# Row sums of squares moved into PSUM, and part of the dense output normalisation split between ScalarE and VectorE

A Trainium2 kernel in raw Bass, reviewed for correctness before it was run.

## The reference

~~~python
import numpy as np
import jax
import jax.numpy as jnp
def _softmax(x, axis=-1):
    return jax.nn.softmax(x, axis=axis)
def _gelu(x):
    return jax.nn.gelu(x, approximate=True)
def _silu(x):
    return jax.nn.silu(x)
def _sigmoid(x):
    return jax.nn.sigmoid(x)
def _layernorm(x, axis=-1, eps=1e-05):
    m = jnp.mean(x, axis=axis, keepdims=True)
    v = jnp.var(x, axis=axis, keepdims=True)
    return (x - m) / jnp.sqrt(v + eps)
def _scatter_add(tgt, idx, src, axis=0):
    return tgt.at[idx].add(src)
def _segment_sum(src, seg, n):
    return jax.ops.segment_sum(src, seg, n)
kernel_name = 'mk_gnn_preln_d1_gnn_r64_00b106'
def setup_inputs(seed: int=0):
    np.random.seed(seed)
    _w = jnp.asarray
    def _rec_inputs():
        import jax
        import jax.numpy as jnp
        _gk = jax.random.key(seed)
        x = -0.0003713 + 1 * jax.random.normal(jax.random.fold_in(_gk, 1), (100000, 128), jnp.float32)
        src = jax.random.randint(jax.random.fold_in(_gk, 2), (25000,), 0, 100000, jnp.int32)
        dst = jnp.minimum((100000 * jax.random.uniform(jax.random.fold_in(_gk, 3), (25000,)) ** 2.0).astype(jnp.int32), 99999)
        _o = jnp.argsort(dst, stable=True)
        src = src[_o]
        dst = dst[_o]
        return (x, src, dst)
    x, src, dst = _rec_inputs()
    def _L0_gnn_setup():
        import jax, jax.numpy as jnp
        import numpy as np
        N = 100000
        E = 15625
        D_IN = 128
        D_OUT = 128
        key = jax.random.key(seed)
        ks = jax.random.split(key, 6)
        ego_embedding = jax.random.normal(ks[0], (N, D_IN), dtype=jnp.float32)
        norm = jax.random.uniform(ks[1], (N, 1), dtype=jnp.float32)
        src = jax.random.randint(ks[2], (E,), 0, N, dtype=jnp.int32)
        dst = jax.random.randint(ks[3], (E,), 0, N, dtype=jnp.int32)
        s = 1.0 / np.sqrt(D_IN)
        W1 = jax.random.uniform(ks[4], (D_IN, D_OUT), dtype=jnp.float32, minval=-s, maxval=s)
        W2 = jax.random.uniform(ks[5], (D_IN, D_OUT), dtype=jnp.float32, minval=-s, maxval=s)
        return {'ego_embedding': ego_embedding, 'norm': norm, 'src': src, 'dst': dst, 'W1': W1, 'W2': W2}
    _L0_gnn_all = _L0_gnn_setup()
    _L0_gnn_in = {k: v for k, v in _L0_gnn_all.items() if k in ('W1', 'W2')}
    del _L0_gnn_all
    return {'x': x, 'src': src, 'dst': dst, 'L0_gnn_W1': _L0_gnn_in['W1'], 'L0_gnn_W2': _L0_gnn_in['W2']}
def reference(x, src, dst, L0_gnn_W1, L0_gnn_W2):
    import jax
    import jax.numpy as jnp
    def _L0_gnn_ref(ego_embedding, norm, src, dst, W1, W2):
        import jax, jax.numpy as jnp
        import numpy as np
        N = 100000
        E = 15625
        D_IN = 128
        D_OUT = 128
        h_src = ego_embedding[src]
        h_dst = ego_embedding[dst]
        msg = h_src @ W1 + h_src * h_dst @ W2
        msg = msg * (norm[src] * norm[dst])
        h_N = jax.ops.segment_sum(msg, dst, num_segments=N)
        h_N = h_N + ego_embedding @ W1
        h = jnp.where(h_N >= 0, h_N, 0.2 * h_N)
        nrm = jnp.sqrt(jnp.sum(h * h, axis=1, keepdims=True))
        h = h / jnp.maximum(nrm, 1e-12)
        return h
    deg = jnp.maximum(jax.ops.segment_sum(jnp.ones(dst.shape, jnp.float32), dst, num_segments=100000), 1.0)
    deg_isqrt = deg ** (-0.5)
    h = jnp.maximum(_layernorm(x, axis=-1), 0.0)
    x = x + _L0_gnn_ref(h, deg_isqrt[:, None], src, dst, L0_gnn_W1, L0_gnn_W2)
    return x
_drawn_inputs = setup_inputs
def setup_inputs(seed=0):
    import zlib
    import numpy as np
    out = dict(_drawn_inputs(seed))
    spreads = {}
    factors = {'L0_gnn_W2': 3.703}
    for name, (base, spread) in spreads.items():
        noise = np.random.default_rng([zlib.crc32(name.encode()), seed]).standard_normal(out[name].shape)
        drawn = base * np.exp(spread * noise) if base else spread * noise
        out[name] = jnp.asarray(drawn.astype(out[name].dtype))
    for name, factor in factors.items():
        out[name] = (out[name] * factor).astype(out[name].dtype)
    return out
~~~

## The kernel before

This version passed the check below.

Parts that the change does not touch are left out, as marked.

~~~python
from contextlib import ExitStack
import numpy as np
import concourse.bass as bass
from concourse import mybir
ALU = mybir.AluOpType
ACT = mybir.ActivationFunctionType
AX = mybir.AxisListType
F32 = mybir.dt.float32
F16 = mybir.dt.float16
BF16 = mybir.dt.bfloat16
I32 = mybir.dt.int32
P = 128
D = 128
EPS = 1e-5
NORM_MIN = 1e-12
SLOPE = 0.2
TD = 16
TE = 4
TS = TD + 2 * TE
NQ = TD // 4
BUFS = 4
XBUFS = 12
UN = 12
class Step:
    def __init__(self, blk, r):
        self.blk, self.r = blk, r
    def __call__(self, d=0):
        return self.blk * UN + (self.r + d)
    def buf(self, d=0, n=BUFS):
        return (self.r + d) % n
    def dma(self, d=0, per=1, n=BUFS):
        return (self.blk * (UN // n) + ((self.r + d) // n + 1)) * (16 * per)
def gnn_preln_kernel(nc, x, src, dst, W1, W2, out):
    N = x.shape[0]
    E = src.shape[0]
    CH = P * TD
    STEPS = -(-N // CH)
    G = STEPS * TE
    assert G * P >= E and D == x.shape[1]
    LASTP = (N - (STEPS - 1) * CH) // TD
    assert (STEPS - 1) * CH + LASTP * TD == N
    Q = G // 2
    QW = 2 * P
    QF = E // QW
    QR = E - QF * QW
    assert QF == Q - 1 and 0 < QR < QW
    RW = G
    RL = E - (P - 1) * RW
    assert 0 < RL <= RW and 2 * RW + TE <= 512
    BEYOND = 1 << 17
    assert N < BEYOND
    PAD = float(1 << 20)
    AHEAD = 5
    LOOPS = (STEPS - 1 - AHEAD) // UN
    srcd = nc.dram_tensor("src_rows", [Q, QW], F32).ap()
    nfd = nc.dram_tensor("same_segment", [Q, QW], BF16).ap()
    GP = G * P
    CW = 4 * P
    padded = nc.dram_tensor("padded_edges", [2, GP], I32).ap()
    sdst = nc.dram_tensor("sorted_dst", [GP + 2, 1], I32).ap()
    ssrc = nc.dram_tensor("sorted_src", [GP + 2, 1], I32).ap()
    flagd = nc.dram_tensor("late_flag", [1, 1], I32).ap()
    lated = nc.dram_tensor("edge_rows", [Q * P, 2 * D], F32).ap()
    with ExitStack() as ctx:
        def sb(name, shape, dt=F32):
            return ctx.enter_context(nc.sbuf_tensor(name, shape, dt))
        def sem(name):
            return ctx.enter_context(nc.semaphore(name))
        def sems(name, n=BUFS):
            return [sem(f"{name}{i}") for i in range(n)]
        ident = sb("ident", [P, P])
# ... lines 72 to 75 left out
        ones = sb("ones", [1, 1])
        xin = sb("xin", [P, BUFS, TD * D])
        ybuf = sb("ybuf", [P, BUFS, TD * D])
        xo = sb("xo", [P, 2, TD * D])
        ct = sb("ct", [P, 2, 4 * D])
        xs = sb("xs", [P, XBUFS, TE, D])
        xd = sb("xd", [P, XBUFS, TE, D])
        srow = sb("srow", [P, BUFS, TE * P])
        ge = sb("ge", [P, 2, 2, TE * P], F16)
        first = sb("first", [P, 1])
        ftab = sb("ftab", [P, 2, RW], F16)
        fcar = sb("fcar", [P, 1], F16)
        fcarf = sb("fcarf", [P, 1])
        s4 = sb("s4", [P, Q, 2])
        cnt = sb("cnt", [P, TE])
        deg = sb("deg", [P, TE])
        same = sb("same", [P, BUFS, TE * P], BF16)
        hs = sb("hs", [P, 2, TE, D])
        hd = sb("hd", [P, 2, TE, D])
        hdt = sb("hdt", [P, 2, TE * P])
        agg = sb("agg", [P, 2, TE * P])
        prod = sb("prod", [P, 2, TE * P])
        msg = sb("msg", [P, 2, TE * D])
        ye = sb("ye", [P, BUFS, TE * D])
        oe = sb("oe", [P, BUFS, TE, D])
        bst = sb("bst", [P, 2, TS * 3])
        mean = bst[:, :, 1::3]
        m2 = bst[:, :, 2::3]
        guard = sb("guard", [P, BUFS, TD + TE])
        sd = sb("sd", [P, 2 * TE])
        rs = sb("rs", [P, 2, 2 * TE])
        scs = sb("scs", [P, 2, 2 * TE])
        bia = sb("bia", [P, 2, 2 * TE])
        ss = sb("ss", [P, BUFS, TD + TE])
        d2 = sb("d2", [P, TD + 3 * TE])
        dd = sb("dd", [P, TD + 3 * TE])
        rd = sb("rd", [P, TD + 3 * TE])
        junk = sb("junk", [P, TD + TE, D], BF16)
        cjk = sb("cjk", [P, TE, RW], BF16)
        idx = sb("idx", [P, STEPS, 3, 2, 2], I32)
        idl = sb("idl", [P, Q, 2], I32)
        nd = sb("nd", [P, Q, 2])
        stage = sb("stage", [P, XBUFS, 2 * TE], I32)
        sstage = sb("sstage", [P, BUFS, TE], I32)
        lstage = sb("lstage", [P, 2, 2], I32)
        nf16 = sb("nf16", [Q, QW], BF16)
        rowi = sb("rowi", [Q, 2], I32)
        lim = sb("lim", [Q, 1])
        endc = sb("endc", [Q, 7])
        flr = sb("flr", [Q, 1])
        fli = sb("fli", [1, 1], I32)
        ucol = sb("ucol", [Q, 1])
        umax = sb("umax", [1, 1])
        ufli = sb("ufli", [1, 1], I32)
        lrow = sb("lrow", [P, 2, 2 * D])
        nat = xo[0:Q, 1, 0:5 * QW].bitcast(I32).rearrange("q (a w) -> q a w", a=5)
        natf = xo[0:Q, 0, :].rearrange("q (a w) -> q a w", a=8)
        df, nf, nl, cloc, fsm, flf, onesq, ioq = (ye[0:Q, k // 2, k % 2 * QW:(k % 2 + 1) * QW] for k in range(8))
        rows = ybuf[0:1, 0, 0:9 * P].rearrange("o (r p) -> o r p", r=9)
        iotai = oe[:, 0, :, :].rearrange("p t f -> p (t f)")[:, 0:QW].bitcast(I32)
        fdp = xo[:, 1, 5 * QW:5 * QW + 2 * RW].bitcast(I32).rearrange("p (a w) -> p a w", a=2)
        fdd = xo[:, 1, 5 * QW + 2 * RW:5 * QW + 3 * RW].bitcast(I32)
        masks = xin[:, 0, :].rearrange("p (k w) -> p k w", k=4)
        crow, crowf, cjunk, cio = (xin[:, 1, k * CW:(k + 1) * CW] for k in range(4))
        cioi = xin[:, 2, 0:CW].bitcast(I32)
        crowi = crow.bitcast(I32)
        place = xin[:, 2, CW:CW + 1].bitcast(I32)
        placek = xin[:, 2, CW + 1:CW + 5]
        tie = xin[:, 2, CW + 5:CW + 9]
        guardi = xin[0:1, 2, CW + 9:CW + 10].bitcast(I32)
        thr, dcf, cacc, rank = (xin[:, 2, 3 * P * 2 + k * G:3 * P * 2 + (k + 1) * G] for k in range(4))
        ecol = xin[:, 3, 0:3 * G].bitcast(I32).rearrange("p (g c) -> p g c", c=3)
        estage = xin[:, 3, 3 * G:3 * G + 6].bitcast(I32).rearrange("p (b c) -> p b c", b=2)
        pt = ctx.enter_context(nc.psum_tensor("pt", [P, 2, 512], F32))
        pu = ctx.enter_context(nc.psum_tensor("pu", [P, 2, 512], F32))
        pe_s = ctx.enter_context(nc.psum_tensor("pe_s", [P, 512], F32))
        pe_d = ctx.enter_context(nc.psum_tensor("pe_d", [P, 512], F32))
        pe_m = ctx.enter_context(nc.psum_tensor("pe_m", [P, 512], F32))
        pe_x = ctx.enter_context(nc.psum_tensor("pe_x", [P, 512], F32))
        turned = [pt[:, 0, :], pt[:, 1, :], pu[:, 0, :], pu[:, 1, :], pe_s[:], pe_d[:], pe_m[:], pe_x[:]]
        s_filled = sem("s_filled")
        s_nat = sem("s_nat")
        s_w = sem("s_w")
        s_zero = sem("s_zero")
        s_ident = sem("s_ident")
        s_iota = sem("s_iota")
        s_const = sem("s_const")
        s_ch = sem("s_ch")
        s_endc = sem("s_endc")
        s_carryrow = sem("s_carryrow")
        s_late = sem("s_late")
        s_ends = sem("s_ends")
        s_carry = sem("s_carry")
        s_firstc = sem("s_firstc")
        s_firsts = sem("s_firsts")
        s_totalrow = sem("s_totalrow")
        s_totals = sem("s_totals")
        s_natf = sem("s_natf")
        s_turn = sem("s_turn")
        s_idx = sem("s_idx")
        s_nfd = sem("s_nfd")
        s_fd = sem("s_fd")
        s_ftab = sem("s_ftab")
        s_flag = sem("s_flag")
# ... lines 180 to 209 left out
        sstaged = sem("sstaged")
        bn_done = sem("bn_done")
        edge_bn_done = sem("edge_bn_done")
        sd_ready = sem("sd_ready")
        rs_chain = sem("rs_chain")
        affine_ready = sem("affine_ready")
        relu_done = sem("relu_done")
        et_done = sem("et_done")
        hdt_done = sem("hdt_done")
        scan_done = sem("scan_done")
        prod_done = sem("prod_done")
        em_done = sem("em_done")
        msg_done = sem("msg_done")
        ye_done = sem("ye_done")
        t_done = sem("t_done")
        t_evac = sem("t_evac")
        m_done = sem("m_done")
        u_evac = sem("u_evac")
        y_done = sem("y_done")
        ss_done = sem("ss_done")
        d2_ready = sem("d2_ready")
        dd_ready = sem("dd_ready")
        rd_ready = sem("rd_ready")
        f_done = sem("f_done")
        late_got = sems("late_got", 2)
        late_put = sem("late_put")
        lstaged = sem("lstaged")
        def steps(eng, do, last):
            for i in range(UN):
                do(Step(0, i), i)
            with eng.Fori(1, LOOPS) as blk:
                for r in range(UN):
                    do(Step(blk, r), None)
            for i in range(LOOPS * UN, last + 1):
                do(Step(LOOPS, i - LOOPS * UN), i)
        def has(i, d):
            return i is None or 0 <= i + d < STEPS
        def whole(n):
            return [(0, n // 16 * 16), (n // 16 * 16, n)] if n % 16 else [(0, n)]
        def chunk(t, s, i, d):
            if i is not None and i + d == STEPS - 1:
                return t[(STEPS - 1) * CH:N, :].rearrange("(p t) f -> p (t f)", t=TD), whole(LASTP)
            return t[bass.ds(s(d) * CH, CH), :].rearrange("(p t) f -> p (t f)", t=TD), whole(P)
        def more(i, d):
            return 16 * (len(whole(LASTP)) - 1) if i is not None and i + d == STEPS - 1 else 0
        block = ctx.enter_context(nc.Block())
        @block.sync
        def _(sp):
            sp.dma_start(w1[:], W1).then_inc(s_w, 16)
            sp.dma_start(w2[:], W2).then_inc(s_w, 16)
            sp.wait_ge(s_filled, 1)
            flat = lambda t, a, b, q: t[a:b].rearrange("(q w) -> q w", q=q)
            for row, shift in ((0, 0), (2, 1), (3, None)):
                rows_of = flat(src, 0, QF * QW, QF) if shift is None else flat(dst, shift, QF * QW + shift, QF)
                for lo, hi in whole(QF):
                    sp.dma_start(nat[lo:hi, row, :], rows_of[lo:hi]).then_inc(s_nat, 16)
            sp.dma_start(nat[1:QF, 1, :], flat(dst, QW - 1, QF * QW - 1, QF - 1)).then_inc(s_nat, 16)
            sp.dma_start(nat[0:1, 1, 1:QW], flat(dst, 0, QW - 1, 1)).then_inc(s_nat, 16)
# ... lines 268 to 290 left out
            def do(s, i):
                if has(i, 0):
                    if has(i, -4):
                        sp.wait_ge(f_done, s(-3))
                    src_rows, parts = chunk(x, s, i, 0)
                    for half, loaded in enumerate((x_loaded, x_loaded2)):
                        f = slice(half * TD * D // 2, (half + 1) * TD * D // 2)
                        for lo, hi in parts:
                            sp.dma_start(xin[lo:hi, s.buf(), f], src_rows[lo:hi, f]).then_inc(loaded[s.buf()], 16)
                    sp.dma_start(
                        same[:, s.buf(), :],
# ... lines 302 to 307 left out
                if has(i, -4):
                    sp.wait_ge(f_done, s(-3))
                    dst_rows, parts = chunk(out, s, i, -4)
                    for lo, hi in parts:
                        sp.dma_start(dst_rows[lo:hi], xo[lo:hi, s.buf(-4, 2), :]).then_inc(out_stored[s.buf(-4)], 16)
                    sp.dma_start(lated[bass.ds(s(-4) * (2 * P), 2 * P), :].rearrange("(h p) w -> p h w", h=2),
                                 oe[:, s.buf(-4), :, :].rearrange("p (h t) f -> p h (t f)", h=2)
                                 ).then_inc(late_stored[s.buf(-4)], 16)
            steps(sp, do, STEPS + 3)
            for b in range(BUFS):
                n = len(range(b, STEPS, BUFS))
                sp.wait_ge(out_stored[b], 16 * n + (more(STEPS - 1, 0) if b == (STEPS - 1) % BUFS else 0))
                sp.wait_ge(late_stored[b], 16 * n)
        @block.gpsimd
        def _(pool):
# ... lines 323 to 330 left out
            with pool.If(unsorted > 0):
                pool.wait_ge(u_begin, 1)
                for a, row in enumerate((0, 3)):
                    pool.dma_start(padded[a].rearrange("(q w) -> q w", q=Q), nat[:, row, :]).then_inc(u_pad, 16)
                pool.iota(cioi, pattern=[[1, CW]], base=0, channel_multiplier=0)
                pool.iota(place, pattern=[[0, 1]], base=0, channel_multiplier=1)
# ... lines 337 to 403 left out
            def gather_rows(s, i, d):
                b = s.buf(d, XBUFS)
                if has(i, d - XBUFS):
                    pool.wait_ge(relu_done, s(d - XBUFS + 1))
                    pool.wait_ge(f_done, s(d - XBUFS + 1))
                after = d - XBUFS + 1
                if has(i, after):
# ... lines 411 to 424 left out
            def do(s, i):
                if has(i, AHEAD):
                    gather_rows(s, i, AHEAD)
                if has(i, -3):
                    b = s.buf(-3)
                    pool.wait_ge(f_done, s(-2))
                    pool.wait_ge(out_stored[b], s.dma(-3) + more(i, -3))
                    if has(i, -4):
# ... lines 433 to 441 left out
            for b in range(BUFS):
                n = len(range(b, STEPS, BUFS))
                pool.wait_ge(scattered[b], 16 * TE * n)
                pool.wait_ge(out_stored[b], 16 * n + (more(STEPS - 1, 0) if b == (STEPS - 1) % BUFS else 0))
                pool.wait_ge(late_stored[b], 16 * n)
            pool.wait_ge(s_flag, 16)
# ... lines 448 to 471 left out
        def _(dve):
# ... lines 473 to 492 left out
            dve.wait_ge(s_ident, 1)
            dve.tensor_scalar(nident[:], ident[:], -1.0, None, ALU.mult).then_inc(s_const, 1)
            dve.wait_ge(s_nat, 16 * (6 + 3 * len(whole(QF))))
            dve.scalar_tensor_tensor(flf, nat[:, 1, :], 0.0, nat[:, 0, :], ALU.add, ALU.is_gt, accum_out=ucol[:]
# ... lines 497 to 525 left out
            with dve.If(unsorted > 0):
# ... lines 527 to 545 left out
                with dve.Fori(0, GP // CW) as c:
# ... lines 547 to 555 left out
                    for k in range(4):
                        dve.wait_ge(u_ch, c * each + (before + 1 + G + k))
                        dve.scalar_tensor_tensor(cjunk, crowf, dcf[:, bass.ds(c * 4 + k, 1)], masks[:, k, :],
                                                 ALU.is_equal, ALU.mult, accum_out=tie[:, k:k + 1]).then_inc(u_ch, 1)
                    dve.wait_ge(u_ch, c * each + (before + 1 + G + 4))
                    dve.tensor_tensor(rank, rank, cacc, ALU.add).then_inc(u_ch, 1)
                    dve.wait_ge(u_ch, c * each + (before + 2 + G + 4))
                    dve.tensor_tensor(rank[:, bass.ds(c * 4, 4)], rank[:, bass.ds(c * 4, 4)], tie, ALU.add
                                      ).then_inc(u_ch, 1)
                dve.wait_ge(u_ch, GP // CW * each + before)
                dve.tensor_scalar(ecol[:, :, 0], rank, 1.0, None, ALU.add).then_inc(u_rank, 1)
                dve.wait_ge(u_rank, 1)
                dve.wait_ge(u_back, 96)
# ... lines 569 to 581 left out
            chain(dve.tensor_tensor_scan(rows[0:1, 3, 0:Q], rows[0:1, 1, 0:Q], rows[0:1, 0, 0:Q], 0.0,
                                         ALU.mult, ALU.add))
            dve.tensor_tensor(rows[0:1, 4, 1:Q], rows[0:1, 2, 1:Q], rows[0:1, 3, 0:Q - 1], ALU.mult).then_inc(s_carryrow, 1)
            dve.wait_ge(s_carry, 1)
            chain(dve.tensor_copy(flr[:], pe_d[0:Q, 0:1]))
            chain(dve.scalar_tensor_tensor(natf[:, 7, :], fsm, flr[:, 0:1], cloc, ALU.mult, ALU.add))
            chain(dve.tensor_scalar(fsm, nl, -1.0, 1.0, ALU.mult, ALU.add))
            chain(dve.tensor_tensor(flf, fsm, natf[:, 7, :], ALU.mult))
            chain(dve.tensor_tensor_scan(cloc[:, ::-1], nl[:, ::-1], flf[:, ::-1], 0.0, ALU.mult, ALU.add))
            dve.tensor_copy(endc[:, 5:6], cloc[:, 0:1])
            dve.tensor_scalar(endc[:, 6:7], cloc[:, 0:1], 0.0, None, ALU.is_equal).then_inc(s_firstc, 1)
# ... lines 593 to 597 left out
            dve.tensor_tensor_scan(rows[0:1, 8, Q - 1::-1], rows[0:1, 7, Q - 1::-1], rows[0:1, 6, Q - 1::-1], 0.0,
                                   ALU.mult, ALU.add).then_inc(s_totalrow, 1)
            dve.wait_ge(s_totals, 1)
            chain(dve.tensor_copy(flr[:], pe_d[0:Q, 0:1]))
            dve.scalar_tensor_tensor(natf[:, 7, :], fsm, flr[:, 0:1], cloc, ALU.mult, ALU.add
                                     ).then_inc(s_natf, 1)
            for h in range(2):
                dve.tensor_copy(idl[:, :, h], turned[3][:, h * P:h * P + Q])
                dve.tensor_scalar(s4[:, :, h], turned[0][:, h * P:h * P + Q], 0.25, None, ALU.mult)
            dve.wait_ge(s_turn, 2)
            for h in range(2):
# ... lines 609 to 613 left out
            chain(dve.memset(first[0:1, :], -1.0))
            dve.tensor_scalar(cjk[:, 0, :], fdp[:, 1, :], first[:, 0:1], None, ALU.is_equal, ALU.add, accum_out=fcarf[:])
            chain(dve.tensor_tensor(fdd, fdp[:, 0, :], fdp[:, 1, :], ALU.subtract))
            dve.tensor_copy(fcar[:], fcarf[:])
            dve.tensor_scalar(fdp[:, 0, :], fdd, 7, None, ALU.logical_shift_right)
            chain(dve.tensor_scalar(fdp[:, 1, :], fdd, 127, None, ALU.bitwise_and))
            dve.tensor_scalar(ftab[:, 0, :], fdp[:, 0, :], 32.0, None, ALU.mult)
            dve.tensor_scalar(ftab[:, 1, :], fdp[:, 1, :], 0.25, None, ALU.mult).then_inc(s_ftab, 1)
            ndf = nd[:].rearrange("p q h -> p (q h)")
            s4f = s4[:].rearrange("p q h -> p (q h)")
# ... lines 624 to 631 left out
            def count_one(s, d, half, k):
                if k == 0:
                    dve.wait_ge(lk_done, s(d) * 2 + (half + 1))
                one = dve.tensor_scalar(cjk[:, half * 2 + k, :], pe_x[:, k * RW:(k + 1) * RW],
                                        s4f[:, bass.ds(s(d) * TE + (half * 2 + k), 1)], None,
                                        ALU.is_equal, ALU.add, accum_out=cnt[:, half * 2 + k:half * 2 + k + 1])
                if k == 1:
                    one.then_inc(cnt_done, 1)
            def degrees(s, d):
                dve.wait_ge(cnt_done, s(d) * 2 + 2)
                dve.scalar_tensor_tensor(deg[:], cnt[:], 1.0, pe_x[:, 2 * RW:2 * RW + TE], ALU.max, ALU.add
                                         ).then_inc(dg_chain, 1)
                dve.wait_ge(dg_chain, s(d + 1))
                dve.tensor_tensor(d2[:, TD + TE:TD + 2 * TE], deg[:], ndf[:, bass.ds(s(d) * TE, TE)], ALU.mult
                                  ).then_inc(dg_done, 1)
            for d in range(2):
# ... lines 648 to 656 left out
            dve.wait_ge(dd_ready, 1)
            dve.reciprocal(rd[:], dd[:]).then_inc(rd_ready, 1)
            degrees(Step(0, 0), 1)
            def row_pair(s, d, at, rows):
                return dve.bn_stats(bst[:, s.buf(d, 2), at * 3:(at + 2) * 3], rows)
            def stats_dense(s, d, first, last, i=None):
# ... lines 663 to 665 left out
                for t in range(first, last, 2):
                    if t == TD // 2:
                        dve.wait_ge(x_loaded2[b], s.dma(d) + more(i, d))
                    pair = row_pair(s, d, t, xin[:, b, t * D:(t + 2) * D].rearrange("p (r f) -> p f r", r=2))
                if last == TD:
                    pair.then_inc(bn_done, 1)
            def stats_edges(s, d, k):
                e = s.buf(d, XBUFS)
                at = k % 2 * 2
                if k == 0:
                    dve.wait_ge(xs_got[e], s.dma(d, TE, XBUFS))
                if k == 2:
                    dve.wait_ge(xd_got[e], s.dma(d, TE, XBUFS))
                rows_in = (xs, xd)[k // 2]
                pair = row_pair(s, d, TD + 2 * k, rows_in[:, e, at:at + 2, :].rearrange("p r f -> p f r"))
                if k == 3:
                    pair.then_inc(edge_bn_done, 1)
            def stats_guard(s, d):
                dve.wait_ge(bn_done, s(d + 1))
                dve.tensor_scalar(guard[:, s.buf(d), 0:TD], m2[:, s.buf(d, 2), 0:TD], NORM_MIN * NORM_MIN / D,
                                  EPS * NORM_MIN * NORM_MIN, ALU.mult, ALU.add)
            def out_edges(s, first, last):
                b, e = s.buf(-2), s.buf(-2, XBUFS)
                for t in range(first, last):
                    dve.scalar_tensor_tensor(oe[:, b, t, :], ye[:, b, t * D:(t + 1) * D], rd[:, TD + t:TD + t + 1],
                                             xd[:, e, t, :], ALU.mult, ALU.add)
            def out_dense(s, first, last):
                b = s.buf(-2)
                for t in range(first, last):
                    f = slice(t * D, (t + 1) * D)
                    row = dve.scalar_tensor_tensor(xo[:, s.buf(-2, 2), f], ybuf[:, b, f], rd[:, t:t + 1],
                                                   xin[:, b, f], ALU.mult, ALU.add)
                if last == TD:
                    row.then_inc(f_done, 1)
            def leaky_quarter(s, q):
                yq = ybuf[:, s.buf(-1), q * 512:(q + 1) * 512]
                done = dve.scalar_tensor_tensor(yq, yq, SLOPE, yq, ALU.mult, ALU.max)
                if q == 3:
                    done.then_inc(y_done, 1)
            stats_dense(Step(0, 0), 0, 0, TD, 0)
            for k in range(4):
                stats_edges(Step(0, 0), 0, k)
            stats_guard(Step(0, 0), 0)
            def do(s, i):
                if has(i, -1):
                    b, h, hp = s.buf(-1), s.buf(-1, 2), s.buf(-2, 2)
                    dve.wait_ge(et_done, s())
                    dve.wait_ge(same_loaded[b], s.dma(-1))
                    if has(i, -3):
                        dve.wait_ge(em_done, s(-2))
                    if i == 1:
                        start = 0.0
                    else:
                        dve.wait_ge(scan_done, s(-1))
                        start = agg[:, hp, TE * P - 1:TE * P]
                    dve.tensor_tensor_scan(agg[:, h, :], same[:, b, :], pe_s[:], start, ALU.mult, ALU.add
                                           ).then_inc(scan_done, 1)
                if has(i, 0):
# ... lines 724 to 728 left out
                if has(i, -1):
                    hh = s.buf(-1, 2)
                    dve.wait_ge(scan_done, s())
                    dve.wait_ge(hdt_done, s())
                    dve.tensor_tensor(prod[:, hh, :], agg[:, hh, :], hdt[:, hh, :], ALU.mult).then_inc(prod_done, 1)
                if has(i, 0):
                    dve.wait_ge(rs_chain, s() * 2 + 1)
                    dve.wait_ge(rd_ready, s(1))
                    dve.tensor_tensor(scs[:, h, :], rs[:, h, :], rd[:, TD + TE:TD + 3 * TE], ALU.mult).then_inc(rs_chain, 1)
                    dve.wait_ge(rs_chain, s() * 2 + 2)
                    dve.scalar_tensor_tensor(bia[:, h, :], mean[:, h, TD:TS], -1.0, scs[:, h, :], ALU.mult, ALU.mult
                                             ).then_inc(affine_ready, 1)
                if has(i, -1):
# ... lines 742 to 749 left out
                if has(i, -2):
                    dve.wait_ge(ss_done, s(-1))
                    dve.tensor_tensor(d2[:, 0:TD + TE], ss[:, s.buf(-2), :], guard[:, s.buf(-2), :], ALU.max
                                      ).then_inc(d2_ready, 1)
                if has(i, 1):
# ... lines 755 to 765 left out
                dve.wait_ge(dd_ready, s(2))
                dve.reciprocal(rd[:], dd[:]).then_inc(rd_ready, 1)
                if has(i, 1):
                    stats_guard(s, 1)
                if has(i, -2):
                    dve.wait_ge(rd_ready, s(2))
                    if has(i, -6):
                        dve.wait_ge(scattered[s.buf(-2)], s.dma(-6, TE))
                        dve.wait_ge(late_stored[s.buf(-2)], s.dma(-6))
                    if has(i, -4):
                        dve.wait_ge(out_stored[s.buf(-4)], s.dma(-4))
                for k in range(4):
                    if has(i, -2):
                        if k < 2:
                            out_edges(s, k * 2, k * 2 + 2)
                        else:
                            out_dense(s, k * 2 - 4, k * 2 - 2)
                    if has(i, 1):
                        stats_edges(s, 1, k)
                for k in range(2):
                    if has(i, -2):
                        out_dense(s, 4 + 3 * k, 7 + 3 * k)
                    if has(i, 2):
                        count_one(s, 2, 1, k)
                if has(i, -2):
                    out_dense(s, 10, 13)
                if has(i, 2):
                    degrees(s, 2)
                if has(i, -2):
                    out_dense(s, 13, TD)
                if has(i, 3):
                    row_masks(s, 3)
                if has(i, -1):
                    mb = msg[:, s.buf(-1, 2), :]
                    dve.wait_ge(msg_done, s())
                    dve.scalar_tensor_tensor(ye[:, s.buf(-1), :], mb, SLOPE, mb, ALU.mult, ALU.max
                                             ).then_inc(ye_done, 1)
            steps(dve, do, STEPS + 1)
        @block.scalar
        def _(act):
            act.wait_ge(dg_done, 1)
            act.activation(dd[:], d2[:], ACT.Sqrt).then_inc(dd_ready, 1)
            def do(s, i):
                def relu_quarter(q):
                    act.wait_ge(t_done, s() * NQ + (q + 1))
                    if q >= 2 or has(i, -1):
                        act.wait_ge(m_done, s() * NQ + (q - 1))
                    act.activation(ct[:, q % 2, :], pt[:, q % 2, :], ACT.Relu).then_inc(t_evac, 1)
                def copy_quarter(q):
                    act.wait_ge(m_done, s() * NQ + (q + 1))
                    act.copy(ybuf[:, s.buf(), q * 512:(q + 1) * 512], pu[:, q % 2, :]).then_inc(u_evac, 1)
                def relu_rows(to, rows, scale, bias):
                    for t in range(TE):
                        last = act.activation(to[:, t, :], rows[:, t, :], ACT.Relu, bias=bias[:, t:t + 1],
                                              scale=scale[:, t:t + 1])
                    return last
                def squares(d, first, last):
                    b = s.buf(d)
                    for t in range(first, last):
                        act.activation(junk[:, t, :], ybuf[:, b, t * D:(t + 1) * D], ACT.Square,
                                       accum_out=ss[:, b, t:t + 1])
                if has(i, 0):
                    act.wait_ge(edge_bn_done, s(1))
                    if has(i, -1):
                        act.wait_ge(affine_ready, s())
                    act.activation(sd[:], m2[:, s.buf(0, 2), TD:TS], ACT.Sqrt, scale=1.0 / D, bias=eps[:, 0:1]
                                   ).then_inc(sd_ready, 1)
                if has(i, -1):
# ... lines 834 to 846 left out
                if has(i, 0):
                    if has(i, -4):
                        act.wait_ge(f_done, s(-3))
                    copy_quarter(0)
                if has(i, -2):
                    b = s.buf(-2)
                    act.wait_ge(ye_done, s(-1))
                    for t in range(TE):
                        last = act.activation(junk[:, TD + t, :], ye[:, b, t * D:(t + 1) * D], ACT.Square,
                                              accum_out=ss[:, b, TD + t:TD + t + 1])
                    last.then_inc(ss_done, 1)
                if has(i, 0):
                    relu_quarter(2)
                    e, h = s.buf(0, XBUFS), s.buf(0, 2)
                    act.wait_ge(affine_ready, s(1))
                    if has(i, -2):
                        act.wait_ge(et_done, s(-1))
                    relu_rows(hs[:, h], xs[:, e], scs[:, h], bia[:, h, 0:TE])
                    copy_quarter(1)
                    relu_quarter(3)
                if has(i, -2):
                    act.wait_ge(d2_ready, s(-1))
                if has(i, 1):
                    act.wait_ge(dg_done, s(2))
                act.wait_ge(rd_ready, s(1))
                act.activation(dd[:], d2[:], ACT.Sqrt).then_inc(dd_ready, 1)
                if has(i, 0):
                    relu_rows(hd[:, h], xd[:, e], scs[:, h, TE:2 * TE], bia[:, h, TE:2 * TE]).then_inc(relu_done, 1)
                if has(i, -1):
                    act.wait_ge(em_done, s())
                    if has(i, -3):
                        act.wait_ge(ye_done, s(-2))
                    act.copy(msg[:, s.buf(-1, 2), :], pe_m[:]).then_inc(msg_done, 1)
                    act.wait_ge(y_done, s())
                    squares(-1, 0, 3)
                if has(i, 0):
                    copy_quarter(2)
                if has(i, -1):
                    squares(-1, 3, 5)
                if has(i, 0):
                    copy_quarter(3)
                if has(i, -1):
                    squares(-1, 5, 10)
            steps(act, do, STEPS + 1)
        @block.tensor
        def _(pe):
            pe.wait_ge(s_const, 1)
            pe.wait_ge(s_unsorted, 1)
            pe.matmul(pe_x[0:1, 0:Q], ucol[:, 0:1], ident[0:Q, 0:Q], start=True, stop=True).then_inc(s_urow, 1)
            pe.wait_ge(s_endc, 1)
            for a, row in enumerate((0, 1, 3, 4)):
                for h in range(2):
                    last = pe.transpose(turned[a][:, h * P:h * P + Q], natf[:, row, h * P:(h + 1) * P], ident[0:Q, 0:Q])
            last.then_inc(s_turn, 1)
            for k, c in enumerate((0, 1, 2, 4)):
# ... lines 902 to 918 left out
            def lookup(s, d, half, i=None):
# ... lines 920 to 926 left out
                for k in range(2):
                    edges = slice((half * 2 + k) * P, (half * 2 + k + 1) * P)
                    for part in range(2):
                        last = pe.matmul(pe_x[:, k * RW:(k + 1) * RW], ge[:, h, 0, edges], ftab[:, part, :],
                                         start=part == 0, stop=part == 1)
                if half:
                    for k in range(TE):
                        last = pe.matmul(pe_x[:, 2 * RW + k:2 * RW + k + 1], ge[:, h, 1, k * P:(k + 1) * P], fcar[:],
                                         start=True, stop=True)
                last.then_inc(lk_done, 1)
# ... lines 937 to 939 left out
            def do(s, i):
                def turn_quarter(q):
                    if q >= 2 or has(i, -1):
                        pe.wait_ge(t_evac, s() * NQ + (q - 1))
                    for t in range(4):
                        f = slice(t * D, (t + 1) * D)
                        col = q * 4 + t
                        pe.matmul(pt[:, q % 2, f], xin[:, s.buf(), col * D:(col + 1) * D], ident[:],
                                  is_transpose=True, start=True, stop=False)
                        last = pe.matmul(pt[:, q % 2, f], mean[:, s.buf(0, 2), col:col + 1].to_broadcast([P, D]),
                                         nident[:], start=False, stop=True)
                    last.then_inc(t_done, 1)
                def mul_quarter(q):
# ... lines 953 to 955 left out
                    for t in range(4):
                        f = slice(t * D, (t + 1) * D)
                        last = pe.matmul(pu[:, q % 2, f], ct[:, q % 2, f], w1[:], start=True, stop=True)
                    last.then_inc(m_done, 1)
# ... lines 960 to 970 left out
                if has(i, -1):
# ... lines 972 to 976 left out
                    for t in range(TE):
                        f = slice(t * D, (t + 1) * D)
                        pe.matmul(pe_m[:, f], hdt[:, h, f], w1[:], start=True, stop=False)
                        pe.matmul(pe_m[:, f], agg[:, h, f], w1[:], start=False, stop=False)
# ... lines 981 to 984 left out
                if has(i, 0):
# ... lines 986 to 992 left out
                    for t in range(TE):
                        f = slice(t * D, (t + 1) * D)
                        pe.transpose(pe_s[:, f], hs[:, h, t, :], ident[:])
                        last = pe.transpose(pe_d[:, f], hd[:, h, t, :], ident[:])
                    last.then_inc(et_done, 1)
            steps(pe, do, STEPS)
def kernel(**inputs):
# ... lines 1000 to 1003 left out
    for name in ("x", "src", "dst", "L0_gnn_W1", "L0_gnn_W2"):
        a = np.ascontiguousarray(inputs[name])
        arrays[f"in_{name}"] = a
        args.append(nc.dram_tensor(f"in_{name}", a.shape, mybir.dt.from_np(a.dtype), kind="ExternalInput").ap())
    out = nc.dram_tensor("out", arrays["in_x"].shape, F32, kind="ExternalOutput").ap()
# ... lines 1009 to 1012 left out
~~~

## The change

The change takes work off VectorE in the output stage. Of each step's 16 dense rows, the last `NZ = 4` are now scaled in place by ScalarE with `ACT.Copy` and a per-partition `rd` scale. VectorE then finishes them with one 512-column add of `xin`, handed over through the new semaphore `z_done`. The sums of squares `ss` move from SBUF to unused columns of the PSUM tensor `pe_x`, so ScalarE's accumulator outputs go to the memory it sits closer to.

~~~diff
--- before.py
+++ after.py
@@ -16,8 +16,9 @@
 SLOPE = 0.2
 TD = 16
 TE = 4
 TS = TD + 2 * TE
+NZ = 4
 NQ = TD // 4
 BUFS = 4
 XBUFS = 12
 UN = 12
@@ -105,9 +106,8 @@
         sd = sb("sd", [P, 2 * TE])
         rs = sb("rs", [P, 2, 2 * TE])
         scs = sb("scs", [P, 2, 2 * TE])
         bia = sb("bia", [P, 2, 2 * TE])
-        ss = sb("ss", [P, BUFS, TD + TE])
         d2 = sb("d2", [P, TD + 3 * TE])
         dd = sb("dd", [P, TD + 3 * TE])
         rd = sb("rd", [P, TD + 3 * TE])
         junk = sb("junk", [P, TD + TE, D], BF16)
@@ -151,8 +151,9 @@
         pe_s = ctx.enter_context(nc.psum_tensor("pe_s", [P, 512], F32))
         pe_d = ctx.enter_context(nc.psum_tensor("pe_d", [P, 512], F32))
         pe_m = ctx.enter_context(nc.psum_tensor("pe_m", [P, 512], F32))
         pe_x = ctx.enter_context(nc.psum_tensor("pe_x", [P, 512], F32))
+        ss = pe_x[:, 400:400 + BUFS * (TD + TE)].rearrange("p (b t) -> p b t", b=BUFS)
         turned = [pt[:, 0, :], pt[:, 1, :], pu[:, 0, :], pu[:, 1, :], pe_s[:], pe_d[:], pe_m[:], pe_x[:]]
         s_filled = sem("s_filled")
         s_nat = sem("s_nat")
         s_w = sem("s_w")
@@ -230,8 +231,9 @@
         d2_ready = sem("d2_ready")
         dd_ready = sem("dd_ready")
         rd_ready = sem("rd_ready")
         f_done = sem("f_done")
+        z_done = sem("z_done")
         late_got = sems("late_got", 2)
         late_put = sem("late_put")
         lstaged = sem("lstaged")
         def steps(eng, do, last):
@@ -692,12 +694,10 @@
             def out_dense(s, first, last):
                 b = s.buf(-2)
                 for t in range(first, last):
                     f = slice(t * D, (t + 1) * D)
-                    row = dve.scalar_tensor_tensor(xo[:, s.buf(-2, 2), f], ybuf[:, b, f], rd[:, t:t + 1],
-                                                   xin[:, b, f], ALU.mult, ALU.add)
-                if last == TD:
-                    row.then_inc(f_done, 1)
+                    dve.scalar_tensor_tensor(xo[:, s.buf(-2, 2), f], ybuf[:, b, f], rd[:, t:t + 1],
+                                             xin[:, b, f], ALU.mult, ALU.add)
             def leaky_quarter(s, q):
                 yq = ybuf[:, s.buf(-1), q * 512:(q + 1) * 512]
                 done = dve.scalar_tensor_tensor(yq, yq, SLOPE, yq, ALU.mult, ALU.max)
                 if q == 3:
@@ -787,13 +787,15 @@
                         out_dense(s, 4 + 3 * k, 7 + 3 * k)
                     if has(i, 2):
                         count_one(s, 2, 1, k)
                 if has(i, -2):
-                    out_dense(s, 10, 13)
+                    out_dense(s, 10, TD - NZ)
                 if has(i, 2):
                     degrees(s, 2)
                 if has(i, -2):
-                    out_dense(s, 13, TD)
+                    b, f = s.buf(-2), slice((TD - NZ) * D, TD * D)
+                    dve.wait_ge(z_done, s(-1))
+                    dve.tensor_tensor(xo[:, s.buf(-2, 2), f], ybuf[:, b, f], xin[:, b, f], ALU.add).then_inc(f_done, 1)
                 if has(i, 3):
                     row_masks(s, 3)
                 if has(i, -1):
                     mb = msg[:, s.buf(-1, 2), :]
@@ -871,8 +873,14 @@
                 act.wait_ge(rd_ready, s(1))
                 act.activation(dd[:], d2[:], ACT.Sqrt).then_inc(dd_ready, 1)
                 if has(i, 0):
                     relu_rows(hd[:, h], xd[:, e], scs[:, h, TE:2 * TE], bia[:, h, TE:2 * TE]).then_inc(relu_done, 1)
+                if has(i, -2):
+                    act.wait_ge(rd_ready, s(2))
+                    for t in range(TD - NZ, TD):
+                        row = ybuf[:, s.buf(-2), t * D:(t + 1) * D]
+                        last = act.activation(row, row, ACT.Copy, scale=rd[:, t:t + 1])
+                    last.then_inc(z_done, 1)
                 if has(i, -1):
                     act.wait_ge(em_done, s())
                     if has(i, -3):
                         act.wait_ge(ye_done, s(-2))
~~~

## The check

The check is the build for the chip, then a run in the instruction-level simulator with its race detector on. The run must end, and the outputs must be finite and agree with the reference within bounds. The ways it can end:

A. it passes
B. a data race: two accesses to the same memory (SBUF, PSUM or DRAM) that nothing orders, a PSUM bank conflict among them
C. a semaphore race: a wait that different increments can meet, or an increment or clear that is not ordered with a wait and can change what the wait sees
D. deadlock or hang: instructions wait on each other for ever, whether the build finds the cycle, the simulator stops, or the run times out
E. NaN or inf turns up in an output or on the way
F. wrong values: finite, but they differ from the reference by more than the check allows
G. a read of memory that was never written or still holds another tile's data, or an access out of bounds
H. the build refuses the kernel: no space, an operand or instruction that the hardware rules do not allow, or a check of the builder such as low-precision accumulation
I. the chip stops the program with an error

## The review, before the run

**Sizes.** N = 100000 and CH = 2048 give STEPS = 49, G = RW = 196 and 2·RW + TE = 396. `ss` takes columns 400 to 479 of `pe_x` (4 slots of 20). It overlaps no lookup column and stays inside the 512-column bank. All eight banks were already taken (`pt` 2, `pu` 2, `pe_s`, `pe_d`, `pe_m`, `pe_x`), so `ss` now shares a bank with live traffic.

**`pe_x` bank (least trusted).** Before the change, only PE (`lookup`) and VectorE (`count_one`, `degrees`) used this bank in the loop, paired by `lk_done`, `cnt_done` and `dg_chain`. Now ScalarE writes it through `accum_out=ss[:, b, t:t+1]`, and VectorE also reads it for `d2`. The Trainium skill's PSUM page states that two different engines on the same bank and quadrant at once collide, even at disjoint columns and even when both only read.

Take trip s = 10.
- ScalarE passes `rd_ready` ≥ 12, scales four rows, waits `em_done` ≥ 10, copies `msg`, and waits `y_done` ≥ 10. It then runs `squares(-1, 0, 3)`, which writes slot 1, columns 420 to 422.
- VectorE, after that same `rd_ready` increment, runs `out_edges`, `stats_edges` and `out_dense`. It then runs `count_one(s, 2, 1, k)`, reading columns 0:196 and 196:392, and `degrees(s, 2)`, reading 392:396.
- The `y_done` and `rd_ready` increments both precede these reads.
- ScalarE's `dg_done` wait in this trip is s(2) = 12, which the previous trip's `degrees` already met.
- In the other direction, `z_done` is raised before `squares`, and VectorE waits for it only after `degrees`. `ss_done` orders the sums only against the next trip's `d2`.

So nothing orders the ScalarE write against the VectorE reads, and both sit in the tail of the same trip.

The PE side has the same gap. The visible PE waits in the loop concern `t_evac`, and nothing shown makes `lookup` wait for `squares` in the tail of the same trip, for that trip's `ye` squares, or for VectorE's `d2` read in it. `lk_done` does not involve ScalarE, and no new wait was added to PE. The column split avoids a byte overlap but not a bank conflict.

**PSUM bits and data.** Lookup matmuls with `start` clear written-bits over the bank, not data. The old kernel already reads k = 0 columns after k = 1's `start`, so `ss` values survive. Every `ss` column is rewritten before its `d2` read.

**Operand rules.** `d2` takes one PSUM input (`ss`) and one SBUF input (`guard`). `accum_out` is fp32, so the 4-byte PSUM write rule holds. Copy with a per-partition scale and no bias tensor looks legal.

**`z_done` counts.** It rises once per trip for i = 2..50, so after trip s it is s−1. VectorE waits `s(-1)` = s−1. Both engines run to STEPS+1.

**`rd`.** The prologue gives `rd_ready` 1 and trip s makes it s+2. ScalarE waits s(2). The next reciprocal overwrites `rd` only after VectorE has passed `z_done`.

**Deadlock.** The scaling waits on a reciprocal whose `dd_ready` ScalarE raised earlier in the same trip. VectorE waits for `z_done` after that reciprocal, so there is no cycle.

**`ybuf`.** For slot s−2, `leaky_quarter` is covered by the previous trip's `y_done` wait. The scaling is ordered after the squares of that slot by its `rd_ready` wait, since VectorE waits for `ss_done` before that reciprocal. VectorE's read waits on `z_done`. Slot reuse waits on `f_done` s(−3), which is now raised by the final add.

**`xo`.** Rows 0–11 come from `out_dense`, rows 12–15 from the add. `f_done` still sits on the last write.

**Numerics.** It is still y·rd + x in fp32 with the product rounded separately, which is far inside bounds.

The doubt left is how strictly the detector treats disjoint columns in one bank. The accesses are unordered on every steady trip, so a bank-level check should find them.

Chances: A 0.21, B 0.70, C 0.01, D 0.01, E 0.01, F 0.02, G 0.01, H 0.02, I 0.01.

Forecast: B

## The result

The version failed with a data race.

~~~text
PsumBankConflict: PSUM bank conflict (core 0): Activation WRITE(pe_x) and the earlier PE WRITE(pe_x) both use PSUM bank 7, partitions 0-31, and nothing orders them: the earlier instruction is PE instruction #175 and engine Activation is only synchronized with PE instructions through #167. Two engines may not access one 2048-byte PSUM bank within the same 32-partition quadrant at the same time, reads included and whether or not their bytes overlap (here partitions 0-127 on PE and 0-127 on Activation): the bank is one single-ported RAM per partition and the hardware does not arbitrate. On trn2 the NEFF runs to completion and NRT reports TRAINIUM_NC_ERROR_TYPE_PSUM_COLLISION (NRT_EXEC_COMPLETED_WITH_ERR, code 1004), a colliding read can return corrupted data and a colliding Activation or DVE write is mostly dropped; measured for every pairing of a PE write, an Activation read or write and a DVE read or write in one block, clean across quadrants and across banks. Order the two with a semaphore wait, or put them on different banks. (neuron-cc's scheduler fences such pairs, in a pass concourse does not run; Tile serializes the accesses to each PSUM bank.)
Prior Instruction I-8929 :  PE Matmult out=[dt.float32@pe_x_set+395:[[512, 128], [1, 1]]] in=[dt.float16@fcar_set:[[1, 128], [1, 1]], dt.float16@ge_set+1920:[[2048, 128], [1, 128]]] start_tensor_calc=True stop_tensor_calc=True tile_size=(128, 128) tile_position=(0, 0)  update:S[lk_done]++1
Current Instruction I-5939 : ACT Activation wait:S[y_done]>=1 out=[dt.bfloat16@junk_set:[[2560, 128], [1, 128]], dt.float32@pe_x_set+400:[[512, 128], [1, 1]]] in=[dt.float32@ybuf_set:[[8192, 128], [1, 128]], 0, 1, 0] func=ActivationFunctionType.Square 
~~~

## The repair

A later version passed the same check. Against the failing version:

~~~diff
--- before.py
+++ after.py
@@ -101,18 +101,19 @@
         oe = sb("oe", [P, BUFS, TE, D])
         bst = sb("bst", [P, 2, TS * 3])
         mean = bst[:, :, 1::3]
         m2 = bst[:, :, 2::3]
         guard = sb("guard", [P, BUFS, TD + TE])
         sd = sb("sd", [P, 2 * TE])
         rs = sb("rs", [P, 2, 2 * TE])
         scs = sb("scs", [P, 2, 2 * TE])
         bia = sb("bia", [P, 2, 2 * TE])
+        ss = sb("ss", [P, BUFS, TD + TE])
         d2 = sb("d2", [P, TD + 3 * TE])
         dd = sb("dd", [P, TD + 3 * TE])
         rd = sb("rd", [P, TD + 3 * TE])
         junk = sb("junk", [P, TD + TE, D], BF16)
         cjk = sb("cjk", [P, TE, RW], BF16)
         idx = sb("idx", [P, STEPS, 3, 2, 2], I32)
         idl = sb("idl", [P, Q, 2], I32)
         nd = sb("nd", [P, Q, 2])
         stage = sb("stage", [P, XBUFS, 2 * TE], I32)
@@ -146,19 +147,18 @@
         thr, dcf, cacc, rank = (xin[:, 2, 3 * P * 2 + k * G:3 * P * 2 + (k + 1) * G] for k in range(4))
         ecol = xin[:, 3, 0:3 * G].bitcast(I32).rearrange("p (g c) -> p g c", c=3)
         estage = xin[:, 3, 3 * G:3 * G + 6].bitcast(I32).rearrange("p (b c) -> p b c", b=2)
         pt = ctx.enter_context(nc.psum_tensor("pt", [P, 2, 512], F32))
         pu = ctx.enter_context(nc.psum_tensor("pu", [P, 2, 512], F32))
         pe_s = ctx.enter_context(nc.psum_tensor("pe_s", [P, 512], F32))
         pe_d = ctx.enter_context(nc.psum_tensor("pe_d", [P, 512], F32))
         pe_m = ctx.enter_context(nc.psum_tensor("pe_m", [P, 512], F32))
         pe_x = ctx.enter_context(nc.psum_tensor("pe_x", [P, 512], F32))
-        ss = pe_x[:, 400:400 + BUFS * (TD + TE)].rearrange("p (b t) -> p b t", b=BUFS)
         turned = [pt[:, 0, :], pt[:, 1, :], pu[:, 0, :], pu[:, 1, :], pe_s[:], pe_d[:], pe_m[:], pe_x[:]]
         s_filled = sem("s_filled")
         s_nat = sem("s_nat")
         s_w = sem("s_w")
         s_zero = sem("s_zero")
         s_ident = sem("s_ident")
         s_iota = sem("s_iota")
         s_const = sem("s_const")
         s_ch = sem("s_ch")
~~~

## Which parts matter

Each of these was run through the same check:

- only the part of the repair at lines 110 to 110 (from `d2 = sb("d2", [P, TD + 3 * TE])`) of the failing version: failed with a data race, as before

## Why

**Fault.** The failing change makes `ss` a view of a PSUM bank that PE and VectorE already use:

`ss = pe_x[:, 400:400 + BUFS * (TD + TE)].rearrange("p (b t) -> p b t", b=BUFS)`

ScalarE writes `ss` through `accum_out=ss[:, b, t:t+1]`. `pe_x` is the eighth PSUM bank, so bank 7 in the message. The `lookup` matmuls write columns 0 to 395 of that bank and `ss` takes 400 to 479. No bytes overlap, but bank and partitions are the same.

**The pair in the message.**
- The ScalarE instruction waits for `y_done` ≥ 1, reads `ybuf` at offset 0 and writes column 400. That is slot 0, row 0. The wait is `act.wait_ge(y_done, s())` with s = 1, so this is the first square of `squares(-1, 0, 3)` in trip 1.
- The PE instruction writes column 395 = 2·196 + 3, reads `ge` at 1920 = 1024 + 512 + 384, and increments `lk_done`. It is the last `fcar` matmul (k = 3) of a `half` = 1 lookup with h = 1.
- If h is the step's parity (its line is left out), the step is odd. Step 1 is already covered: in trip 1 ScalarE waits `dg_done` ≥ s(2) = 3, which follows the `degrees` of steps 0 to 2. That leaves step 3, the lookup that trip 1's `count_one(s, 2, 1, k)` consumes.

**Why nothing orders them.**
- The consumer of that lookup is VectorE, which waits for `lk_done` ≥ 3·2 + 2 = 8 in `count_one`. That call comes after every place in VectorE's trip where `y_done` can be raised, because the printed tail holds no `leaky_quarter` call.
- So `y_done` ≥ 1 tells ScalarE nothing about `lk_done` = 8.
- `degrees` for step 3 raises `dg_done` to 4, and ScalarE asks for 4 only in trip 2.
- The message says ScalarE is synchronised with PE through #167. A `half` = 1 lookup issues 4 + 4 = 8 matmuls, which fits #168 to #175 if they are numbered consecutively.

**Repair.** It has two parts. One adds `ss = sb("ss", [P, BUFS, TD + TE])` beside `d2`. The other deletes the `pe_x` view.

The added line run alone still failed as before. The view below it rebinds `ss`, so every use still reached `pe_x`. The deletion is therefore what removes the fault. The SBUF line is needed so that the name still exists; the deletion alone was not run.

This is a cure and does not merely silence the check. In the printed loop code ScalarE no longer touches `pe_x`, and VectorE's `d2` no longer reads it, so the bank is back to its PE–VectorE handshake. The price is that the sums return to SBUF.

`NZ`, `z_done`, the in-place `ACT.Copy` scaling and the wide add remain in the passing version. They have nothing to do with the fault. In trip 1 the scaling does not even run, since `has(i, -2)` is false.

**Not settled.** The run reports one pair only. By the code, ScalarE's squares against VectorE's `count_one` and `degrees` reads also look unordered, but no run shows that report. Parts of the PE loop are left out, so the exact instruction at #167 is not known. Keeping `ss` in PSUM with added waits was not run.

## On a chip

Yes, whenever the two accesses coincide in time. The Trainium skill's PSUM page says that two engines on one bank and quadrant at once are not arbitrated, even at disjoint columns, that the run ends with status 1004, and that a colliding ScalarE write is mostly dropped, which here would leave old contents or PE's data where the sums of squares for the row norms should be. Whether they coincide in this kernel depends on timing, and no chip run is shown.

## The review in hindsight

The forecast was right. The deciding step was to place `ss` in the full eight-bank map and apply the rule by bank: "The column split avoids a byte overlap but not a bank conflict." It also followed `y_done`, `dg_done`, `z_done` and `ss_done` and found that none of them ordered ScalarE's squares against VectorE's reads of that bank in the same trip.

It worked through the ScalarE–VectorE pair in detail. The pair reported was ScalarE against PE, which it covered more briefly: "nothing shown makes `lookup` wait for `squares`", and "`lk_done` does not involve ScalarE".

One small gap is that it argued the PE side mainly as `lookup` failing to wait for ScalarE. The report is the other direction, where ScalarE fails to wait for an earlier lookup, which the review touched only in its clause on `lk_done`. The printed code shows that direction too: `lk_done` = 8 is waited for by `count_one` only after `y_done` has been raised. It also traced a steady trip, although trip 1 already has the fault without the scaling block.

## What to carry to other kernels

When a buffer moves into spare columns of a PSUM bank, list every engine that touches any column of that bank and find the wait that orders each pair of accesses by different engines, in both directions. Disjoint columns do not help, because the conflict goes by bank and 32-partition quadrant. Semaphores that ordered the buffer's own bytes in SBUF need not order it against its new neighbours. An `accum_out` operand counts as a write by its engine like any other output.
